# A change to a kernel

A Trainium2 kernel in raw Bass. Each change is traced through the code before it is run; then its result is given, and at the end why.

## The inputs

The reference program's inputs, by name, type and shape:

~~~text
x: float32 [6250, 64]
src: int32 [200000]
dst: int32 [200000]
edge_attr_32: float32 [200000, 32]
edge_type_4: int32 [200000]
L0_gnn_W: float32 [4, 64, 64]
L0_gnn_b: float32 [4, 64]
L0_gnn_w_ih: float32 [192, 64]
L0_gnn_w_hh: float32 [192, 64]
L0_gnn_b_ih: float32 [192]
L0_gnn_b_hh: float32 [192]
L1_gnn_W: float32 [64, 64]
L1_gnn_a: float32 [1, 128]
L3_gnn_u: float32 [16, 1]
L3_gnn_W1: float32 [97, 128]
L3_gnn_b1: float32 [128]
L3_gnn_W2: float32 [128, 64]
L3_gnn_b2: float32 [64]
~~~

## The kernel

This version passes the check below. Parts that the changes do not touch are left out, as marked.

~~~python
import concourse.bass as bass
from concourse import mybir
from contextlib import ExitStack
from itertools import count
from math import prod
F32 = mybir.dt.float32
BF16 = mybir.dt.bfloat16
F16 = mybir.dt.float16
I32 = mybir.dt.int32
ALU = mybir.AluOpType
ACT = mybir.ActivationFunctionType
AX = mybir.AxisListType
P = 128
N = 6250
NB = 49
NP = NB * P
D = 64
FA = 32
KT = 4
STEPS = 4
# ... lines 21 to 28 left out
STR = 4
# ... lines 30 to 39 left out
BT = 8
NBT = EC // BT
MW = NB + P
SC = 16
SRT_W = FA + 1
CH = 7
# ... lines 46 to 49 left out
HALF = 25 * P
# ... lines 51 to 63 left out
def build(nc, x, src, dst, attr, etype, W0, b0, wih, whh, bih, bhh, W1g, a1, u3, W13, b13, W23, b23, out):
# ... lines 65 to 76 left out
    def sems(st, *names):
        made_here = [nc.alloc_semaphore(n) for n in names]
        st.held += made_here
        return made_here
# ... lines 81 to 83 left out
    def sb(st, name, shape, dt=F32):
        return st.enter_context(nc.sbuf_tensor(f"{name}_{next(made)}", shape, dt))
    ps_all = top.enter_context(nc.psum_tensor("ps_all", [P, 8 * 512], F32))
    def bank(b, n=1):
        return ps_all[:, b * 512:(b + n) * 512]
    def along(ap, n):
        p, k = ap.shape
        return ap.rearrange("p (k a) -> p k a", a=1).broadcast_to((p, k, n))
    def across(ap, k):
        p, n = ap.shape
        return ap.rearrange("p (a n) -> p a n", a=1).broadcast_to((p, k, n))
    def later(i, at):
        return not isinstance(i, int) or i >= at
    with top:
        rec_d = nc.dram_tensor("rec_d", (P * W + DUM, 1), I32).ap()
        cnt_d = [nc.dram_tensor(f"cnt{k}_d", (ROWS, 512), F16).ap() for k in range(2)]
        csum_d = nc.dram_tensor("csum_d", (NP, NP), F32).ap()
        xs_d = nc.dram_tensor("xs_d", (XN * P, P), F32).ap()
        srt_d = nc.dram_tensor("srt_d", (ET, SRT_W), F32).ap()
        keys_d = nc.dram_tensor("keys_d", (P, EC), F32).ap()
        pos_d = nc.dram_tensor("pos_d", (P, EC), I32).ap()
        seg_d = nc.dram_tensor("seg_d", (ET, 2 * FA), F32).ap()
        car_d = nc.dram_tensor("car_d", (P, 2 * FA), F32).ap()
        same_d = nc.dram_tensor("same_d", (TW,), F32).ap()
# ... lines 108 to 113 stand in the diff
        ones = sb(top, "ones", [P, P])
        st_src = sb(top, "st_src", [P, NB])
        cn_src = sb(top, "cn_src", [P, NB])
        exT = sb(top, "exT", [1, 3 * P], I32)
        with ExitStack() as rank:
            posI2 = sb(rank, "posI2", [P, EC], I32)
            srcF = sb(rank, "srcF", [P, EC])
            sF = sb(rank, "sF", [P, EC])
            dF = sb(rank, "dF", [P, EC])
            lF = sb(rank, "lF", [P, EC])
            payI = sb(rank, "payI", [P, EC], I32)
            trash = sb(rank, "trash", [P, EC])
            trash2 = sb(rank, "trash2", [P, EC])
            triB = sb(rank, "triB", [P, P])
            identb = sb(rank, "identb", [P, P], BF16)
            S = [sb(rank, f"S{h}", [P, BT, NB], BF16) for h in range(2)]
            M = [sb(rank, f"M{h}", [P, BT, MW], BF16) for h in range(2)]
            base = sb(rank, "base", [NB, MW], I32)
            hist = sb(rank, "hist", [NB, NBT, MW], F16)
            def marks(dve, h, at):
                cols = bass.ds(at, BT)
                dve.tensor_tensor(S[h][:, :, :], across(iota[:, 0:NB], BT), along(sF[:, cols], NB), ALU.is_equal)
                dve.tensor_tensor(M[h][:, :, 0:NB], across(iota[:, 0:NB], BT), along(dF[:, cols], NB), ALU.is_equal)
                return dve.tensor_tensor(M[h][:, :, NB:MW], across(iota[:, :], BT), along(lF[:, cols], P), ALU.is_equal)
            with Phase() as ph:
                (s_c, s_m, s_ld, s_df, s_def, s_v, s_z) = sems(
# ... lines 140 to 151 left out
                def _(pool):
                    pool.memset(srcI[:, :], NODUM).then_inc(s_m, 1)
                    pool.memset(dstI[:, :], NODUM).then_inc(s_m, 1)
                    pool.memset(etI[:, :], 0).then_inc(s_m, 1)
                    pool.iota(iota[:, :], [[1, P]], base=0, channel_multiplier=0,
                              allow_small_or_imprecise_dtypes=True).then_inc(s_c, 1)
                    pool.iota(ioC[:, :], [[1, EC]], base=-TAIL, channel_multiplier=0,
                              allow_small_or_imprecise_dtypes=True).then_inc(s_c, 1)
                    pool.memset(ident[:, :], 0.0).then_inc(s_z, 1)
                    pool.memset(ones[:, :], 1.0).then_inc(s_z, 1)
                    pool.wait_ge(s_z, 2)
                    pool.affine_select(out=ident[:, :], in_=ident[:, :], compare_op=ALU.not_equal, fill=1.0, base=0,
                                       pattern=[[-1, P]], channel_multiplier=1).then_inc(s_c, 1)
                    pool.affine_select(out=tri[:, :], in_=ones[:, :], compare_op=ALU.is_gt, fill=0.0, base=0,
                                       pattern=[[1, P]], channel_multiplier=-1).then_inc(s_c, 1)
                @block.sync
                def _(sp):
                    sp.wait_ge(s_m, 3)
                    for tile, a in ((srcI, src), (dstI, dst), (etI, etype)):
                        sp.dma_start(tile[0:P - 1, :], a[0:(P - 1) * EC].rearrange("(p c) -> p c", c=EC)).then_inc(s_ld, 16)
                        sp.dma_start(tile[P - 1:P, 0:TAIL], a[(P - 1) * EC:E].rearrange("(p c) -> p c", p=1)).then_inc(s_ld, 16)
                    sp.wait_ge(s_df, 2)
                    sp.dma_start(rec_d[0:P * W, :].rearrange("(p w) a -> p (w a)", p=P), dflt[:, :]).then_inc(s_def, 16)
                    for half in range(2):
                        extra = cnt_d[half][XB:ROWS, :].rearrange("(p q) c -> p q c", q=QP)
                        for k in range(XN // 14):
                            sp.dma_start(extra[:, 14 * k:14 * k + 14, :],
                                         zc[0:HP, :].rearrange("p (q c) -> p q c", c=512)).then_inc(s_def, 16)
                    sp.wait_ge(s_def, 16 * (1 + 2 * (XN // 14)))
                @block.vector
                def _(dve):
# ... lines 183 to 185 left out
                    dve.wait_ge(s_c, 4)
                    dve.tensor_copy(identb[:, :], ident[:, :])
                    dve.wait_ge(s_ld, 96)
# ... lines 189 to 201 left out
            with Phase() as ph:
                s_mk = sems(ph, "b_marks0", "b_marks1")
                s_us = sems(ph, "b_used0", "b_used1")
                s_kp = sems(ph, "b_kept0", "b_kept1")
                (s_tick, s_v, s_ps, s_st, s_G, s_oh, s_bt, s_gt, s_tt, s_xo, s_ex, s_xe, s_tab, s_wr, s_c) = sems(
# ... lines 207 to 225 left out
                E1 = sb(ph, "E1", [P, 32, P])
# ... lines 227 to 239 left out
                def _(pool):
                    pool.iota(ioW, [[1, TW]], base=0, channel_multiplier=0,
                              allow_small_or_imprecise_dtypes=True).then_inc(s_c, 1)
                    pool.iota(win[:, :], [[1, 32]], base=0, channel_multiplier=32,
                              allow_small_or_imprecise_dtypes=True).then_inc(s_c, 1)
                    pool.iota(six[:, :], [[1, 1]], base=0, channel_multiplier=1,
                              allow_small_or_imprecise_dtypes=True).then_inc(s_c, 1)
                @block.sync
                def _(sp):
                    sp.wait_ge(s_tab, 1)
                    sp.dma_start(same_d.rearrange("(p c) -> p c", p=P), same[:, :]).then_inc(s_wr, 16)
                    sp.dma_start(dest_d.rearrange("(p c) -> p c", p=P), destI[:, :]).then_inc(s_wr, 16)
                    sp.wait_ge(s_wr, 32)
# ... lines 253 to 361 left out
                def _(pe):
                    def counted(i, h):
# ... lines 364 to 375 left out
                    pe.matmul(psH[0:NB, 200:202], tri[0:NB, 0:NB], rs[:, :], start=True, stop=True,
                              skip_group_check=True).then_inc(s_st, 1)
# ... lines 378 to 385 left out
                    pe.matmul(psH[:, 204:205], tri[:, :], tot[:, :], start=True, stop=True,
                              skip_group_check=True).then_inc(s_xo, 1)
# ... lines 388 to 397 left out
                def _(act):
                    with act.Fori(0, NBT // 2) as i:
                        for h in range(2):
                            act.wait_ge(s_us[h], i + 1)
                            act.sem_inc(s_tick, 1)
                            act.activation(hist[:, bass.ds(i * 2 + h, 1), :].rearrange("s a c -> s (a c)"), psC[h],
                                           ACT.Copy).then_inc(s_kp[h], 1)
                    act.wait_ge(s_bt, 1)
                    for b in range(7):
                        n = 2 if b == 6 else 5
                        cp = act.activation(GT[:, b * 5:b * 5 + n, :], psT[:, b, 0:n * 100].rearrange("p (c k) -> p c k", k=100),
                                            ACT.Copy)
                    cp.then_inc(s_gt, 1)
            with Phase() as ph:
# ... lines 412 to 420 left out
                part = [sb(ph, f"part{k}", [NB, MW], I32) for k in range(2)]
# ... lines 422 to 426 left out
                (lo, hi, rI) = (sb(ph, n, [P, BT], I32) for n in ("lo", "hi", "rI"))
# ... lines 428 to 439 left out
                def _(sp):
                    sp.dma_start(keys_d, srcF[:, :]).then_inc(s_kd, 16)
                    sp.wait_ge(s_pos[3], NBT // 4)
                    sp.dma_start(pos_d, posI2[:, :]).then_inc(s_pd, 16)
                    sp.wait_ge(s_kd, 16)
                    sp.wait_ge(s_pd, 16)
                def column(j):
                    at = (j % 2) * MW
                    return psQ[j // 4][:, (j % 4) // 2, at:at + MW]
                @block.tensor
                def _(pe):
# ... lines 451 to 458 left out
                    def looked(i, b, h, half):
# ... lines 460 to 466 left out
                        for j in range(half * 4, half * 4 + 4):
# ... lines 468 to 470 left out
                            if j < BT - 1:
                                pe.matmul(psH, S[b][:, j, :], M[b][:, j, :], start=False, stop=True,
                                          skip_group_check=True).then_inc(s_hist, 1)
                            pe.matmul(column(j), sT[h][:, j, :], before[:, :], start=True, stop=False, skip_group_check=True)
                            pe.matmul(column(j), sK[h][:, j, :], hi16[h][:, :], start=False, stop=False,
                                      skip_group_check=True)
                            mm = pe.matmul(column(j), Gm[h][:, j, :], M[b][:, j, :], start=False, stop=True,
                                           skip_group_check=True)
# ... lines 479 to 509 left out
                def _(act):
                    def copied(h):
# ... lines 512 to 532 left out
                def _(dve):
# ... lines 534 to 542 left out
                    def read(i, b, half):
                        h = b % 2
                        dve.wait_ge(s_Q, (i * 4 + b) * 2 + half + 1)
                        for j in range(half * 4, half * 4 + 4):
                            q = column(j)
                            to = pq[half][:, j % 4, :]
                            dve.scalar_tensor_tensor(to[:, 0:NB], q[:, 0:NB], 1.0, M[b][:, j, 0:NB], ALU.mult, ALU.mult,
                                                     accum_out=rr[h][:, j, 0:1])
# ... lines 551 to 553 left out
                    def placed(i, b):
                        h = b % 2
                        cols = bass.ds(i * (4 * BT) + b * BT, BT)
# ... lines 557 to 597 left out
                def _(pool):
                    with pool.Fori(0, NBT // 4) as i:
                        for c in range(2):
                            pool.wait_ge(s_pos[2 * c], i + 1)
                            pool.wait_ge(s_pos[2 * c + 1], i + 1)
                            pool.sem_inc(s_tick, 1)
                            for b in (2 * c, 2 * c + 1):
                                for j in range(BT):
                                    pool.indirect_dma_start(rec_d, bass.IndirectOffsetOnAxis(posS[b][:, j:j + 1], 0),
                                                            payS[b][:, j:j + 1], None).then_inc(s_sc[b], 16)
                    for b in range(4):
                        pool.wait_ge(s_sc[b], 16 * BT * (NBT // 4))
        with Phase() as ph:
            s_sd = sems(ph, "d_marks0", "d_marks1")
            s_mk = sems(ph, *(f"d_keys{q}" for q in range(STR)))
            s_mm = sems(ph, *(f"d_counted{q}" for q in range(STR)))
# ... lines 614 to 667 left out
            def _(act):
                def turn(i, u):
                    for q in range(STR):
                        act.wait_ge(s_mm[q], i * 4 + (u + 1))
                        if later(i, 1):
                            act.wait_ge(s_even[q * 4 + u], i * 16)
                            act.wait_ge(s_odd[q * 4 + u], i * 16)
                        act.activation(R[q][u][:, :], ps[q][u % 2], ACT.Copy).then_inc(s_ev[q], 1)
                for u in range(4):
                    turn(0, u)
                with act.Fori(1, IT) as i:
                    for u in range(4):
                        turn(i, u)
# ... lines 681 to 701 left out
            def stores(eng, kind, half, done):
                with eng.Fori(0, IT) as i:
                    to = [nc.values_load_multi_w_load_instructions(
# ... lines 705 to 714 left out
            def _(sp):
                sp.dma_start(rec[:, :], rec_d[0:P * W, :].rearrange("(p w) a -> p (w a)", p=P)).then_inc(s_ld, 16)
                sp.dma_start(smF[:, :], same_d[0:W].rearrange("(a n) -> a n", a=1).broadcast_to((P, W))).then_inc(s_ld, 16)
                sp.dma_start(dsT[:, :], dest_d.rearrange("(a n) -> a n", a=1)).then_inc(s_ld, 16)
                sp.wait_ge(s_ld, 48)
                stores(sp, mybir.EngineType.SP, 0, s_even)
                for k in range(4 * STR):
                    sp.wait_ge(s_even[k], 16 * IT)
                    sp.wait_ge(s_odd[k], 16 * IT)
            @block.gpsimd
            def _(pool):
                pool.iota(ioH[:, :], [[1, 512]], base=0, channel_multiplier=0,
                          allow_small_or_imprecise_dtypes=True).then_inc(s_c, 1)
                pool.wait_ge(s_ld, 48)
                stores(pool, mybir.EngineType.Pool, 1, s_odd)
        X = sb(top, "X", [P, NB, D])
# ... lines 731 to 750 left out
        class Scans:
# ... lines 752 to 760 left out
                self.low = sb(st, "low", [P, 1])
                self.sv = srt_d.rearrange("(p c) w -> p c w", p=P)
                self.gv = seg_d.rearrange("(p c) w -> p (c w)", p=P)
            def pool_first(self, pool):
                pool.dma_start(cur[1:P, 0:1], self.sv[0:P - 1, EC - 1, FA:FA + 1],
                               allow_slow_non_contiguous=True).then_inc(self.s_pv, 16)
# ... lines 767 to 771 left out
            def pool(self, pool):
                lo, hi = self.lo, self.hi
# ... lines 774 to 785 left out
            def first(self, dve, link):
# ... lines 787 to 813 left out
        class Sorted:
# ... lines 815 to 827 left out
            def fetched(self, pool, c, k, full):
                cols = bass.ds(c * SC, SC)
# ... lines 830 to 834 left out
            def more(self, pool, n):
                rows, cols = [nc.values_load_multi_w_load_instructions(
# ... lines 837 to 842 left out
            def pool(self, pool):
                whole = TAIL // SC // 2
                lo, hi = self.lo, self.hi
# ... lines 846 to 889 left out
        with l0:
            H3 = [sb(l0, f"H3{k}", [P, NB, 3 * D], BF16) for k in range(2)]
            AGH = sb(l0, "AGH", [P, NP])
# ... lines 893 to 897 left out
            with Phase() as ph:
# ... lines 899 to 903 left out
                S = sb(ph, "S", [P, NB, 2 * D])
                rest = sb(ph, "rest", [P, NB, D])
                tiles = norm_tiles(ph, "e_")
                psw = bank(0).rearrange("p (k m) -> p k m", k=4)
# ... lines 908 to 912 left out
                def _(pool):
                    pool.memset(raw[:, :, :], 0.0).then_inc(s_z, 1)
                    pool.memset(BK[:, :, :, :], 0.0).then_inc(s_z, 1)
                    pool.memset(X[:, NB - 1, :], 0.0).then_inc(s_z, 1)
                    pool.memset(S[:, :, 0:D], 0.0).then_inc(s_z, 1)
# ... lines 918 to 953 left out
                def _(act):
                    norm_act(act, tiles, s_var, s_dev)
                    act.wait_ge(s_f, 1)
                    act.activation(H3[0][:, :, 0:D], feat, ACT.Copy).then_inc(s_p0, 1)
                    for i in range(NL):
                        act.wait_ge(s_tr, i + 1)
                        act.activation(AGH[:, i * LOT * P:(i + 1) * LOT * P].rearrange("p (k m) -> p k m", m=P),
                                       pst[i % 2][:, 0:LOT, :], ACT.Copy).then_inc(s_cp, 1)
                        if i == 2:
                            act.wait_ge(s_r1, 1)
                            act.activation(H3[0][:, :, D:2 * D], rest[:, :, :], ACT.Copy).then_inc(s_p1, 1)
                @block.vector
                def _(dve):
# ... lines 967 to 974 left out
                    for u in range(2):
                        rows = slice(u * D, (u + 1) * D)
# ... lines 977 to 983 left out
            def gnn_step(st):
                first, final = st == 0, st == STEPS - 1
                lots = {0: (0, 17, None), 1: (17, 34, (0, 56)), 2: (34, 49, (56, XN))}.get(st)
                Hc, Hn = H3[st % 2], H3[(st + 1) % 2]
                with Phase() as ph:
                    t = f"f{st}_"
                    s_ld = sems(ph, *(t + f"load{b}" for b in range(4)))
# ... lines 991 to 995 left out
                    C = [sb(ph, f"C{b}", [P, CH, 2, 512], F16) for b in range(4)]
# ... lines 997 to 1109 left out
                    def _(pool):
                        for y in range(XN // 2):
                            k = y % 2
                            if k == 0:
                                at = nc.values_load_multi_w_load_instructions(
# ... lines 1115 to 1129 left out
                    def _(pe):
                        def counted(y):
# ... lines 1132 to 1202 left out
                        def gates(i, u):
# ... lines 1204 to 1209 left out
                            for k in range(4):
                                to = (psRZ if k < 2 else psN)[D:2 * D, (k % 2) * 256:(k % 2) * 256 + w]
# ... lines 1212 to 1241 left out
                    def _(act):
# ... lines 1243 to 1254 left out
                        def post(i, u):
# ... lines 1256 to 1258 left out
                            hi = slice(D, 2 * D)
# ... lines 1260 to 1273 left out
                            act.activation(RT[hi, 256:256 + w], psRZ[hi, 256:256 + w], ACT.Sigmoid,
                                           bias=gb[hi, 1:2]).then_inc(s_sig, 1)
# ... lines 1276 to 1293 left out
                    def _(dve):
                        link = Chain(dve, s_v)
                        def extra(y):
                            k, e, j = y % 2, y // CH, y % CH
                            if first:
                                dve.wait_ge(s_ld[e % 4], 32 * (e // 4 + 1))
# ... lines 1300 to 1305 left out
                                dve.sem_inc(s_xs, 1)
                            to = nc.values_load_multi_w_load_instructions(
# ... lines 1308 to 1310 left out
                            for u in range(2):
                                at = AGH[0:D, bass.ds(to[u], P)]
# ... lines 1313 to 1316 left out
                            dve.sem_inc(s_xd, 1)
                        if first:
# ... lines 1319 to 1321 left out
                            dve.sem_inc(s_bz, 1)
                        else:
                            dve.wait_ge(s_b, 16)
                        for y in range(XN // 2):
                            extra(y)
                        hi = slice(D, 2 * D)
                        def summed(i, u, ch):
# ... lines 1329 to 1331 left out
                            dve.wait_ge(s_ld[b], n * 32 + 96)
# ... lines 1333 to 1337 left out
                            to = cs[k % 2][:, :, 0:nu, :].rearrange("p s d n -> p (s d) n") if nu == 2 else cs[k % 2][:, :, 0, :]
# ... lines 1339 to 1342 left out
                            dve.sem_inc(s_cs, 1)
                        def agg(i, u):
                            g = i * BODY + u
                            w = pairs(g) * P
                            at = AGH[0:D, bass.ds(g * 256, w)]
                            dve.wait_ge(s_T, g + 1)
                            if first:
# ... lines 1350 to 1352 left out
                                dve.sem_inc(s_bb, 1)
# ... lines 1354 to 1356 left out
                            dve.tensor_tensor(GH[u % 2][0:D, 0:w], psA[0:D, 0:w], at, ALU.add).then_inc(s_agg, 1)
                        def pretanh(i, u):
# ... lines 1359 to 1363 left out
                            dve.tensor_tensor(tt[hi, 0:w], psN[hi, 0:w], tt[hi, 0:w], ALU.add).then_inc(s_tt, 1)
                        def feat_(i, u):
# ... lines 1366 to 1371 left out
                            dve.tensor_tensor(h, tt[hi, 0:w], nn[hi, 0:w], ALU.add).then_inc(s_h, 1)
                        def rest(i, u):
# ... lines 1374 to 1376 left out
                            if final:
                                dve.wait_ge(s_tr, g + 1)
                                dve.tensor_tensor(X[:, blocks, :], psTr[:, 0:nu, D:2 * D], X[:, blocks, :], ALU.add).then_inc(s_p2, 1)
                                return
                            dve.wait_ge(s_p0, g + 1)
                            dve.tensor_tensor(r1[:, 0:nu, :], psTr[:, 0:nu, D:2 * D], Hn[:, blocks, 0:D],
                                              ALU.subtract).then_inc(s_r1, 1)
                            dve.wait_ge(s_p1, g + 1)
                            dve.tensor_tensor(Hn[:, blocks, 2 * D:3 * D], r1[:, 0:nu, :], Hn[:, blocks, D:2 * D],
                                              ALU.subtract).then_inc(s_p2, 1)
# ... lines 1387 to 1392 left out
                        def slot(i, u, prev, on):
# ... lines 1394 to 1401 left out
                            if prev is not None:
                                rest(*prev)
                            side(i, u, 3, on)
                        if scans:
                            scans.first(dve, link)
# ... lines 1407 to 1409 left out
                        post_per = (2 if first else 0) + 1 + 2
                        side_per = 2 * CH if first else 0
                        n0 = link.base + link.n
                        with dve.Fori(1, stop) as i:
                            link.enter(i - 1, BODY * (post_per + (side_per if first else (Scans.PER if final else 0))))
                            for u in range(BODY):
                                slot(i, u, (i, u - 1) if u else (i - 1, BODY - 1), final)
                        link.leave(n0, stop - 1)
                        slot(stop, 0, (stop - 1, BODY - 1), False)
                        agg(stop, 0)
                        pretanh(stop, 0)
                        feat_(stop, 0)
                        rest(stop, 0)
            for st in range(STEPS):
                gnn_step(st)
        with ExitStack() as late:
# ... lines 1426 to 1440 stand in the diff
                psh = [bank(5 + k)[:, 0:LOT * D].rearrange("p (k m) -> p k m", m=D) for k in range(2)]
                block = ph.enter_context(nc.Block())
                @block.gpsimd
                def _(pool):
                    pool.memset(raw[:, :], 0.0).then_inc(s_z, 1)
                    pool.memset(S[:, :, 0:D], 0.0).then_inc(s_z, 1)
                @block.sync
                def _(sp):
# ... lines 1449 to 1458 stand in the diff
                    pe.transpose(psw[:, 0:P], raw[:, :], ident[:, :])
                    pe.matmul(psw[:, 128:128 + 2 * D], ones[0:1, :], ar[:, :], start=True, stop=True).then_inc(s_tp, 1)
                    pe.wait_ge(s_w, 1)
                    pe.wait_ge(s_in, 1)
                    for i in range(NL):
                        if i >= 2:
                            pe.wait_ge(s_c, i - 1)
                        for k in range(LOT):
                            mm = pe.transpose(pst[i % 2][:, k, :], S[:, i * LOT + k, :], ident[:, :])
                        mm.then_inc(s_t, 1)
                        pe.wait_ge(s_c, i + 1)
                        if i >= 2:
                            pe.wait_ge(s_hc, i - 1)
# ... lines 1472 to 1477 stand in the diff
                    for i in range(NL):
                        act.wait_ge(s_t, i + 1)
                        if i >= 2:
                            act.wait_ge(s_h, i - 1)
                        act.activation(stT[:, i % 2, :, :], pst[i % 2][:, 0:LOT, :], ACT.Copy).then_inc(s_c, 1)
                @block.vector
                def _(dve):
                    link = Chain(dve, s_v)
                    norm_dve(dve, link, S[:, :, D:2 * D], tiles, s_var, s_dev)
                    dve.sem_inc(s_in, 1)
                    dve.wait_ge(s_tp, 1)
                    dve.tensor_copy(ab[:, :], psw[:, 128:128 + 2 * D])
                    dve.tensor_copy(Wh[:, :], psw[:, 0:D]).then_inc(s_w, 1)
                    for i in range(NL):
                        dve.wait_ge(s_h, i + 1)
                        dve.tensor_copy(H[:, i * LOT:(i + 1) * LOT, :], psh[i % 2]).then_inc(s_hc, 1)
                    dve.wait_ge(s_hc, NL)
                    t3 = tiles[0]
                    for k in range(2):
# ... lines 1497 to 1511 stand in the diff
                return mm
            def copied_out(act, O):
                for j, (at, n, k) in enumerate(PC):
                    cp = act.activation(O[0:k * D, at:at + n], accs[0:k * D, j, 0:n], ACT.Copy)
                return cp
            def turned_out(pe, O, s_on, s_tn):
                for j in range(25):
                    g = j // 4
                    if j % 4 == 0 and g >= 2:
                        pe.wait_ge(s_on, g - 1)
                    k = P if j < 24 else D
                    mm = pe.transpose(bank(g % 2)[:, (j % 4) * P:(j % 4) * P + k], O[0:k, j * P:(j + 1) * P], ident[0:k, 0:k])
                    if j % 4 == 3 or j == 24:
                        mm.then_inc(s_tn, 1)
            def nodes_out(dve, to, s_tn, s_on):
                for g in range(7):
                    dve.wait_ge(s_tn, g + 1)
                    n = 4 if g < 6 else 1
                    v = bank(g % 2).rearrange("p (k m) -> p k m", m=P)
                    cp = dve.tensor_copy(to[:, g * 4:g * 4 + n, :], v[:, 0:n, 0:D])
                    if n == 4:
                        cp = dve.tensor_copy(to[:, 25 + g * 4:25 + g * 4 + n, :], v[:, 0:n, D:2 * D])
# ... lines 1534 to 1594 stand in the diff
                        dve.tensor_scalar(HD[s % 2][:, :], H[:, s, :], rden[:, 0:1], None, ALU.mult).then_inc(s_hd, 1)
                    largest(0)
                    for s in range(NB):
                        if s + 1 < NB:
                            largest(s + 1)
                        weighted(s)
                    nodes_out(dve, left, s_tn, s_on)
                    dve.tensor_scalar(below, left, 0.0, None, ALU.min).then_inc(s_m, 1)
                    link(dve.scalar_tensor_tensor(X[:, :, :], left, 0.0, X[:, :, :], ALU.max, ALU.add))
                    dve.wait_ge(s_x, 1)
# ... lines 1605 to 1648 stand in the diff
                s_ld = sems(ph, "s_load0", "s_load1", "s_load2")
                (s_v, s_var, s_dev, s_f, s_mm, s_o, s_tn, s_on) = sems(
                    ph, *("s_" + n for n in ("dve", "var", "dev", "feat", "counted", "out", "turned",
                                             "nodes")))
                tiles = norm_tiles(ph, "s_")
                C = [sb(ph, f"C{k}", [P, NP]) for k in range(3)]
                F = sb(ph, "F", [P, NB, D])
                O = sb(ph, "O", [P, HALF])
                scans = Scans(ph, 24, NS)
                block = ph.enter_context(nc.Block())
                @block.gpsimd
                def _(pool):
                    scans.pool(pool)
                @block.sync
                def _(sp):
                    for s in range(NB):
                        if s >= 3:
                            sp.wait_ge(s_mm, s - 2)
                        sp.dma_start(C[s % 3][:, :], csum_d[s * P:(s + 1) * P, :]).then_inc(s_ld[s % 3], 16)
                @block.vector
                def _(dve):
                    link = Chain(dve, s_v)
                    norm_dve(dve, link, F[:, :, :], tiles, s_var, s_dev)
                    dve.sem_inc(s_f, 1)
                    for i in range(2):
                        for u in range(4):
                            for k in range(4):
                                scans.quarter(dve, link, i, u, k)
                    nodes_out(dve, tiles[0], s_tn, s_on)
                    dve.tensor_tensor(X[:, :, :], X[:, :, :], tiles[0][:, :, :], ALU.add)
                @block.scalar
                def _(act):
                    norm_act(act, tiles, s_var, s_dev)
                    act.wait_ge(s_mm, NB)
                    copied_out(act, O).then_inc(s_o, 1)
                @block.tensor
                def _(pe):
                    pe.wait_ge(s_f, 1)
                    for s in range(NB):
                        pe.wait_ge(s_ld[s % 3], 16 * (s // 3 + 1))
                        accumulated(pe, F[:, s, :], C[s % 3], s == 0).then_inc(s_mm, 1)
                    pe.wait_ge(s_o, 1)
                    turned_out(pe, O, s_on, s_tn)
        with Phase() as ph:
            (s_v, s_tail, s_turn, s_row, s_back, s_car, s_id, s_st, s_ld, s_bt, s_b, s_f, s_t, s_c, s_h, s_r, s_o, s_x) = sems(
# ... lines 1694 to 1730 left out
            def _(pool):
                pool.iota(bnd[:, :], [[EC, P]], base=0, channel_multiplier=0,
                          allow_small_or_imprecise_dtypes=True).then_inc(s_st, 1)
                pool.wait_ge(s_id, 1)
                for b in range(NB):
                    pool.indirect_dma_start(sg[:, b, :], None, seg_d,
                                            bass.IndirectOffsetOnAxis(endI[:, b:b + 1], 0)).then_inc(s_g, 16)
                pool.wait_ge(s_car, 16)
                for b in range(NB):
                    pool.indirect_dma_start(cg[:, b, :], None, car_d,
                                            bass.IndirectOffsetOnAxis(rowI[:, b:b + 1], 0)).then_inc(s_k, 16)
            @block.sync
            def _(sp):
                for dst_ap, src_ap in ((w1[:, :], W13[0:K3, :]), (wu[:, :], W13[K3:K3 + 1, :]), (w2[:, :], W23),
                                       (br[:, :], b13.rearrange("(a n) -> a n", a=1)), (ur[:, :], u3[0:1, :]),
                                       (b2r[:, :], b23.rearrange("(a n) -> a n", a=1))):
                    sp.dma_start(dst_ap, src_ap).then_inc(s_ld, 16)
                sp.wait_ge(s_back, 2)
                sp.dma_start(car_d, carS[:, :]).then_inc(s_car, 16)
                sp.wait_ge(s_car, 16)
            @block.vector
            def _(dve):
# ... lines 1753 to 1755 left out
                dve.tensor_copy(contE[:, :], whole[:, 0:1].broadcast_to((P, 2 * FA))).then_inc(s_tail, 1)
# ... lines 1757 to 1773 left out
                dve.sem_inc(s_row, 1)
# ... lines 1775 to 1828 left out
            def _(act):
                act.wait_ge(s_b, 1)
                for i in range(NL):
                    act.wait_ge(s_t, i + 1)
                    act.activation(stT[:, :, :], pst[0:K3, 0:LOT, :], ACT.Copy).then_inc(s_c, 1)
                    act.wait_ge(s_h, i + 1)
                    act.activation(hd[:, :, :], psh[:, 0:LOT, :], ACT.Relu, bias=b1c[:, 0:1]).then_inc(s_r, 1)
# ... lines 1836 to 1839 left out
            def _(sp):
                sp.dma_start(out[0:(NB - 1) * P, :].rearrange("(b p) f -> p b f", p=P), X[:, 0:NB - 1, :]).then_inc(s_out, 16)
                sp.dma_start(out[(NB - 1) * P:N, :], X[0:N - (NB - 1) * P, NB - 1, :]).then_inc(s_out, 16)
                sp.wait_ge(s_out, 32)
# ... lines 1844 to 1860 left out
~~~

## The check

Each version is built for the chip and then run in the instruction-level simulator with its race detector on. The run must end, and the outputs must be finite and agree with the reference within bounds. A version can fail by a data race, a semaphore race, a deadlock, NaN or inf, wrong values, a read of memory that it has not written, or a refusal by the build. The simulator fills memory that was never written with NaN and refuses most reads of bytes that still belong to an earlier tile. The race detector takes semaphore waits and drains, with what follows from them, as order. Queue order serves between TensorE's matmuls and transposes, except in the row-tile case below; on another engine it does not order a compute instruction's write after an earlier compute instruction's read, whatever the distance. It also counts as data races, when nothing orders them, two engines on one PSUM bank and 32-partition quadrant, reads included; two matmuls from different row tiles of one tiling mode into one bank and quadrant; and two Pool instructions in which different Q7 cores both read or both write the same 16 partitions, the cores being counted from each operand's start partition. A wait on an engine's compute instruction covers its earlier compute instructions. Most reads of SBUF or PSUM bytes last written under another tensor's name are refused, padding included.

## Change 1, to the kernel above

~~~diff
--- before.py
+++ after.py
@@ -108,6 +108,7 @@
         dest_d = nc.dram_tensor("dest_d", (TW,), I32).ap()
         base_d = nc.dram_tensor("base_d", (D, NP), F32).ap()
         dot_d = nc.dram_tensor("dot_d", (NP,), F32).ap()
+        dot3_d = nc.dram_tensor("dot3_d", (3, NP), BF16).ap()
         iota = sb(top, "iota", [P, P])
         ident = sb(top, "ident", [P, P])
         tri = sb(top, "tri", [P, P])
@@ -1426,15 +1427,18 @@
             H = sb(late, "H", [P, NB, D])
             a_s = sb(late, "a_s", [P, 2, NB])
             with Phase() as ph:
-                (s_ld, s_z, s_v, s_var, s_dev, s_tp, s_w, s_in, s_t, s_c, s_h, s_hc, s_dt, s_dot) = sems(
+                (s_ld, s_z, s_v, s_var, s_dev, s_tp, s_w, s_in, s_t, s_c, s_h, s_hc, s_dt, s_row, s_cut, s_dot) = sems(
                     ph, *("l_" + n for n in ("load", "zero", "dve", "var", "dev", "turned", "weights", "staged", "turned2",
-                                             "sbuf", "products", "copied", "dots", "dotsout")))
+                                             "sbuf", "products", "copied", "dots", "dotrows", "dotparts", "dotsout")))
                 S = sb(ph, "S", [P, NB, 2 * D])
                 raw = sb(ph, "raw", [P, 2 * D])
                 ar = sb(ph, "ar", [1, 2 * D])
                 ab = sb(ph, "ab", [P, 2 * D])
                 Wh = sb(ph, "Wh", [P, D])
                 stT = sb(ph, "stT", [P, 2, LOT, P])
+                row = sb(ph, "row", [NB, P])
+                rest = [sb(ph, f"rest{k}", [NB, P]) for k in range(3)]
+                cut = sb(ph, "cut", [NB, 3, P], BF16)
                 tiles = norm_tiles(ph, "l_")
                 psw = bank(0)
                 pst = [bank(1 + 2 * k, 2).rearrange("p (k m) -> p k m", m=P) for k in range(2)]
@@ -1449,10 +1453,10 @@
                     sp.wait_ge(s_z, 2)
                     sp.dma_start(raw[0:D, D:2 * D], W1g).then_inc(s_ld, 16)
                     sp.dma_start(ar[:, :], a1).then_inc(s_ld, 16)
-                    sp.wait_ge(s_dt, 1)
-                    sp.dma_start(dot_d.rearrange("(b p) -> p b", p=P), a_s[:, 1, :],
-                                 allow_slow_non_contiguous=True).then_inc(s_dot, 16)
-                    sp.wait_ge(s_dot, 16)
+                    sp.wait_ge(s_cut, 1)
+                    sp.dma_start(dot_d.rearrange("(b p) -> b p", p=P), row[:, :]).then_inc(s_dot, 16)
+                    sp.dma_start(dot3_d.rearrange("k (b p) -> b k p", p=P), cut[:, :, :]).then_inc(s_dot, 16)
+                    sp.wait_ge(s_dot, 32)
                 @block.tensor
                 def _(pe):
                     pe.wait_ge(s_ld, 32)
@@ -1472,6 +1476,8 @@
                         for k in range(LOT):
                             mm = pe.matmul(psh[i % 2][:, k, :], stT[:, i % 2, k, :], Wh[:, :], start=True, stop=True)
                         mm.then_inc(s_h, 1)
+                    pe.wait_ge(s_dt, 1)
+                    pe.transpose(psw[0:NB, 0:P], a_s[:, 1, :], ident[:, :]).then_inc(s_row, 1)
                 @block.scalar
                 def _(act):
                     norm_act(act, tiles, s_var, s_dev)
@@ -1497,15 +1503,19 @@
                         link(dve.tensor_tensor(t3[:, :, :], H[:, :, :], across(ab[:, k * D:(k + 1) * D], NB), ALU.mult))
                         link(dve.tensor_reduce(a_s[:, k, :], t3[:, :, :], AX.X, ALU.add))
                     dve.sem_inc(s_dt, 1)
+                    dve.wait_ge(s_row, 1)
+                    link(dve.tensor_copy(row[:, :], psw[0:NB, 0:P]))
+                    link(dve.tensor_scalar(rest[0][:, :], row[:, :], 0.2, None, ALU.mult))
+                    for k in range(3):
+                        link(dve.tensor_copy(cut[:, k, :], rest[k][:, :]))
+                        if k < 2:
+                            link(dve.tensor_tensor(rest[k + 1][:, :], rest[k][:, :], cut[:, k, :], ALU.subtract))
+                    dve.sem_inc(s_cut, 1)
             PC = [(j * 512, 512, 2) for j in range(6)] + [(6 * 512, P, 1)]
-            EP = [(j * 256, 256, 2) for j in range(12)] + [(12 * 256, P, 1)]
-            NPC = len(EP)
             accs = bank(0, 7).rearrange("p (b n) -> p b n", b=7)
-            def piece(tile, j):
-                at, n, k = EP[j]
-                return tile[:, :].rearrange("p (h n) -> p h n", h=2)[:, 0:k, at:at + n]
-            def accumulated(pe, lhsT, tile, first):
-                for j, (at, n, k) in enumerate(PC):
+            def accumulated(pe, lhsT, tile, first, lo=0, hi=7):
+                for j in range(lo, min(hi, 7)):
+                    at, n, k = PC[j]
                     for h in range(k):
                         mm = pe.matmul(accs[h * D:(h + 1) * D, j, 0:n], lhsT, tile[:, h * HALF + at:h * HALF + at + n],
                                        start=first, stop=True, skip_group_check=True)
@@ -1534,61 +1544,73 @@
                     cp.then_inc(s_on, 1)
                 dve.wait_ge(s_on, 7)
             with Phase() as ph:
-                s_ld = sems(ph, "n_load0", "n_load1", "n_load2")
-                (s_rd, s_v, s_b, s_a, s_u, s_e, s_pr, s_hd, s_mm, s_m, s_x, s_o, s_tn, s_on) = sems(
-                    ph, *("n_" + n for n in ("dots", "dve", "biases", "sizes", "leaky", "exp", "weighted", "scaled", "counted",
+                s_ld = sems(ph, *(f"n_load{k}" for k in range(4)))
+                (s_rd, s_v, s_b, s_r, s_u, s_e, s_pr, s_hd, s_mm, s_m, s_x, s_o, s_tn, s_on) = sems(
+                    ph, *("n_" + n for n in ("dots", "dve", "biases", "positive", "leaky", "exp", "weighted", "scaled", "counted",
                                              "below", "elu", "out", "turned", "nodes")))
-                ad = sb(ph, "ad", [P, 2 * HALF])
-                C = [sb(ph, f"C{k}", [P, 2 * HALF]) for k in range(3)]
-                T = [sb(ph, f"T{k}", [P, 2 * HALF]) for k in range(2)]
-                E1 = [sb(ph, f"E1{k}", [P, 2, 256]) for k in range(3)]
-                E2 = [sb(ph, f"E2{k}", [P, 2, 256]) for k in range(3)]
-                low, md, e1, lk, den1, rden = (sb(ph, n, [P, 1]) for n in ("low", "md", "e1", "lk", "den1", "rden"))
+                ad = sb(ph, "ad", [P, NP])
+                C = [sb(ph, f"C{k}", [P, NP]) for k in range(4)]
+                L = [sb(ph, f"L{k}", [P, NP]) for k in range(2)]
+                low, md, e1, lk, den1, rden, least = (sb(ph, n, [P, 1]) for n in ("low", "md", "e1", "lk", "den1", "rden", "least"))
                 as1 = sb(ph, "as1", [P, NB])
-                as2 = sb(ph, "as2", [P, NB])
+                as8 = sb(ph, "as8", [P, NB])
+                ad3 = sb(ph, "ad3", [67, 2304], BF16)
+                ones3 = sb(ph, "ones3", [67, P], BF16)
                 bias = [sb(ph, f"bias{k}", [P, 1]) for k in range(2)]
-                den = sb(ph, "den", [P, NPC])
+                den = sb(ph, "den", [P, 2])
                 HD = [sb(ph, f"HD{k}", [P, D]) for k in range(2)]
-                O = T[0]
-                left = T[1][:, 0:NB * D].rearrange("p (b f) -> p b f", f=D)
-                below = C[0][:, 0:NB * D].rearrange("p (b f) -> p b f", f=D)
+                O = C[1]
+                left = L[0][:, 0:NB * D].rearrange("p (b f) -> p b f", f=D)
+                below = L[1][:, 0:NB * D].rearrange("p (b f) -> p b f", f=D)
+                room = (bank(6)[:, P:512], bank(7))
+                NU, MID = 14, 3072
+                parts = (slice(0, MID), slice(MID, NP))
+                def piece(k):
+                    at = k // 2 * 896 + k % 2 * 384
+                    return slice(at, at + (512 if k % 2 else 384))
+                def parts3(k):
+                    g, at = k // 5, piece(k // 5 * 5).start
+                    return slice(32 * g, 32 * g + 3), slice(piece(k).start - at, piece(k).stop - at)
                 block = ph.enter_context(nc.Block())
                 @block.sync
                 def _(sp):
-                    sp.dma_start(ad[:, 0:NP], dot_d.rearrange("(a n) -> a n", a=1).broadcast_to((P, NP))).then_inc(s_rd, 16)
+                    sp.dma_start(ad[:, :], dot_d.rearrange("(a n) -> a n", a=1).broadcast_to((P, NP))).then_inc(s_rd, 16)
+                    for g in range(3):
+                        at, to = piece(5 * g).start, piece(min(5 * g + 4, NU - 1)).stop
+                        sp.dma_start(ad3[32 * g:32 * g + 3, 0:to - at], dot3_d[:, at:to]).then_inc(s_rd, 16)
                     for s in range(NB):
-                        if s >= 3:
-                            sp.wait_ge(s_mm, s - 2)
-                        sp.dma_start(C[s % 3][:, 0:NP], csum_d[s * P:(s + 1) * P, :]).then_inc(s_ld[s % 3], 16)
+                        if s >= 4:
+                            sp.wait_ge(s_mm, s - 3)
+                        sp.dma_start(C[s % 4][:, :], csum_d[s * P:(s + 1) * P, :]).then_inc(s_ld[s % 4], 16)
                 @block.vector
                 def _(dve):
                     link = Chain(dve, s_v)
-                    dve.wait_ge(s_rd, 16)
-                    link(dve.tensor_reduce(low[:, :], ad[:, 0:NP], AX.X, ALU.min))
-                    dve.tensor_scalar(ad[:, 0:NP], ad[:, 0:NP], low[:, 0:1], None, ALU.subtract)
+                    dve.memset(ones3[:, :], 1.0)
+                    link(dve.memset(least[:, :], 0.5))
+                    dve.wait_ge(s_rd, 64)
+                    link(dve.tensor_reduce(low[:, :], ad[:, :], AX.X, ALU.min))
+                    dve.tensor_scalar(ad[:, :], ad[:, :], low[:, 0:1], None, ALU.subtract)
                     link(dve.tensor_scalar(as1[:, :], a_s[:, 0, :], low[:, 0:1], None, ALU.add))
-                    link(dve.tensor_scalar(as2[:, :], as1[:, :], 2.0 / 3.0, None, ALU.mult))
+                    link(dve.tensor_scalar(as8[:, :], as1[:, :], 0.8, None, ALU.mult))
                     def largest(s):
-                        t = T[s % 2][:, 0:NP]
-                        dve.wait_ge(s_ld[s % 3], 16 * (s // 3 + 1))
+                        t = L[s % 2][:, :]
+                        dve.wait_ge(s_ld[s % 4], 16 * (s // 4 + 1))
                         if s >= 2:
-                            dve.wait_ge(s_e, NPC * (s - 1))
-                        link(dve.scalar_tensor_tensor(t, C[s % 3][:, 0:NP], 1.0, ad[:, 0:NP], ALU.min, ALU.mult))
+                            dve.wait_ge(s_pr, 2 * (s - 1))
+                        link(dve.scalar_tensor_tensor(t, C[s % 4][:, :], 1.0, ad[:, :], ALU.min, ALU.mult))
                         link(dve.tensor_reduce(md[:, :], t, AX.X, ALU.max))
-                        link(dve.tensor_tensor(e1[:, :], md[:, :], as1[:, s:s + 1], ALU.add))
-                        link(dve.scalar_tensor_tensor(lk[:, :], e1[:, :], 0.2, e1[:, :], ALU.mult, ALU.max))
-                        dve.scalar_tensor_tensor(bias[s % 2][:, :], as1[:, s:s + 1], 0.6, lk[:, :], ALU.mult,
-                                                 ALU.subtract).then_inc(s_b, 1)
+                        link(dve.tensor_scalar(e1[:, :], md[:, :], as1[:, s:s + 1], -1.0, ALU.add, ALU.mult))
+                        link(dve.scalar_tensor_tensor(lk[:, :], e1[:, :], 0.2, e1[:, :], ALU.mult, ALU.min))
+                        dve.scalar_tensor_tensor(bias[s % 2][:, :], a_s[:, 0, s:s + 1], 0.2, lk[:, :], ALU.mult,
+                                                 ALU.add).then_inc(s_b, 1)
                     def weighted(s):
-                        for j, (at, n, k) in enumerate(EP):
-                            i = s * NPC + j
-                            c = piece(C[s % 3], j)
-                            dve.wait_ge(s_e, i + 1)
-                            dve.scalar_tensor_tensor(c, E1[i % 3][:, 0:k, 0:n], 1.0, c, ALU.mult, ALU.mult,
-                                                     accum_out=den[:, j:j + 1]).then_inc(s_pr, 1)
-                        dve.wait_ge(s_pr, (s + 1) * NPC)
-                        link(dve.tensor_reduce(den1[:, :], den[:, :], AX.X, ALU.add))
-                        link(dve.tensor_scalar(den1[:, :], den1[:, :], 0.5, None, ALU.max))
+                        for k, part in enumerate(parts):
+                            c = C[s % 4][:, part]
+                            dve.wait_ge(s_e, s * NU + NU // 2 * (k + 1))
+                            dve.scalar_tensor_tensor(c, L[s % 2][:, part], 1.0, c, ALU.min, ALU.mult,
+                                                     accum_out=den[:, k:k + 1]).then_inc(s_pr, 1)
+                        dve.wait_ge(s_pr, 2 * s + 2)
+                        link(dve.scalar_tensor_tensor(den1[:, :], den[:, 0:1], den[:, 1:2], least[:, :], ALU.add, ALU.max))
                         link(dve.reciprocal(rden[:, :], den1[:, :]))
                         if s >= 2:
                             dve.wait_ge(s_mm, s - 1)
@@ -1605,44 +1627,45 @@
                     dve.scalar_tensor_tensor(X[:, :, :], below, -1.0, X[:, :, :], ALU.add, ALU.add)
                 @block.scalar
                 def _(act):
-                    def sized(i):
-                        s, j = divmod(i, NPC)
-                        t = piece(T[s % 2], j)
-                        at, n, k = EP[j]
-                        if j == 0:
+                    def positive(n):
+                        s, k = divmod(n, NU)
+                        if k == 0:
                             act.wait_ge(s_b, s + 1)
-                        if i >= 3:
-                            act.wait_ge(s_pr, i - 2)
-                        act.activation(E2[i % 3][:, 0:k, 0:n], t, ACT.Abs, bias=as2[:, s:s + 1],
-                                       scale=2.0 / 3.0).then_inc(s_a, 1)
-                    def powered(i):
-                        s, j = divmod(i, NPC)
-                        at, n, k = EP[j]
-                        act.wait_ge(s_u, i + 1)
-                        act.activation(E1[i % 3][:, 0:k, 0:n], E1[i % 3][:, 0:k, 0:n], ACT.Exp, bias=bias[s % 2][:, 0:1],
-                                       scale=0.6).then_inc(s_e, 1)
-                    for i in range(NB * NPC + 2):
-                        if i < NB * NPC:
-                            sized(i)
-                        if i >= 2:
-                            powered(i - 2)
+                        if n >= 2:
+                            act.wait_ge(s_e, n - 1)
+                        act.activation(room[k % 2], ad[:, piece(k)], ACT.Relu, bias=as8[:, s:s + 1],
+                                       scale=0.8).then_inc(s_r, 1)
+                    def powered(n):
+                        s, k = divmod(n, NU)
+                        act.wait_ge(s_u, n + 1)
+                        act.activation(L[s % 2][:, piece(k)], room[k % 2], ACT.Exp,
+                                       bias=bias[s % 2][:, 0:1]).then_inc(s_e, 1)
+                    for n in range(NB * NU):
+                        if n % NU == 0:
+                            positive(n)
+                        if n % NU < NU - 1:
+                            positive(n + 1)
+                        powered(n)
                     act.wait_ge(s_mm, NB)
                     copied_out(act, O).then_inc(s_o, 1)
                     act.wait_ge(s_m, 1)
                     act.activation(below, below, ACT.Exp).then_inc(s_x, 1)
-                @block.gpsimd
-                def _(pool):
-                    for s in range(NB):
-                        for j, (at, n, k) in enumerate(EP):
-                            i = s * NPC + j
-                            pool.wait_ge(s_a, i + 1)
-                            pool.tensor_tensor(E1[i % 3][:, 0:k, 0:n], piece(T[s % 2], j), E2[i % 3][:, 0:k, 0:n],
-                                               ALU.add).then_inc(s_u, 1)
                 @block.tensor
                 def _(pe):
-                    for s in range(NB):
-                        pe.wait_ge(s_hd, s + 1)
-                        accumulated(pe, HD[s % 2][:, :], C[s % 3], s == 0).then_inc(s_mm, 1)
+                    for s in range(NB + 1):
+                        for k in range(NU):
+                            if s < NB:
+                                pe.wait_ge(s_r, s * NU + k + 1)
+                                rows, cols = parts3(k)
+                                pe.matmul(room[k % 2], ones3[rows, :], ad3[rows, cols], start=False, stop=True,
+                                          skip_group_check=True).then_inc(s_u, 1)
+                            if s and k >= NU // 2:
+                                if k == NU // 2:
+                                    pe.wait_ge(s_hd, s)
+                                j = k - NU // 2
+                                mm = accumulated(pe, HD[(s - 1) % 2][:, :], C[(s - 1) % 4], s == 1, j, j + 1)
+                        if s:
+                            mm.then_inc(s_mm, 1)
                     pe.wait_ge(s_o, 1)
                     turned_out(pe, O, s_on, s_tn)
             with Phase() as ph:
~~~

### Trace

1. Hunks in order.
 - A new DRAM tensor `dot3_d` (3, NP) in BF16.
 - First `late` phase: semaphores `s_row` and `s_cut`; tiles `row`, `rest`, `cut`; `sp` waits `s_cut` and stores twice (`s_dot` 32).
 - PE adds a transpose into `psw[0:NB, 0:P]` (bank 0). DVE copies it out and cuts it into three bf16 parts.
 - `EP`, `NPC` and the old `piece` go; `accumulated` gains `lo, hi`.
 - Second `late` phase: four `C`, two `L`, `ad3`, `ones3`, and `room` = bank 6 columns 128..511 and bank 7. New `piece` and `parts3`. The `s_a`/Pool path goes and `s_r` comes.
 - ACT writes `room`, PE adds into it with `start=False`, ACT exponentiates it into `L`. PE interleaves `accumulated` for block s-1 at k = 7..13.

2. Dot rows. `a_s[:, 1, :]` is [128, 49], so the transpose gives [49, 128] in bank 0. Earlier users of bank 0 are the `ab` and `Wh` copies, which precede `dve.sem_inc(s_dt, 1)` with linked operations between. DVE reads `psw` after `s_row`. Each `rest[k]`, `cut[:, k]` pair is chained with `link`, and `s_cut` follows. `sp` waits 32 on `s_dot` after two stores, so both DRAM tensors are written before the phase ends. Three bf16 parts of 0.2·row carry about fp32 precision. This closes.

3. Does `ad3` fit? `piece(k)` starts at k//2·896 + k%2·384, with length 384 or 512. Group 0 spans 0..2176, group 1 spans 2176..4480 (2304 wide, the tile's width), and group 2 spans 4480..6272. `parts3(13)` gives rows 64:67, columns 1280..1792. Four loads make 64, matching `dve.wait_ge(s_rd, 64)`. PE reaches its first read through `s_r`, which follows `s_b`, which follows that DVE wait; `ones3` is covered the same way. Operands start at partitions 0, 32 and 64, which are legal row tile positions.

4. Row tiles in one bank: k=4 uses rows 0:3 into bank 6 and k=6 uses rows 32:35 into bank 6. PE k=6 waits `s_r` 7; `positive(6)` waits `s_e` 5, so `powered(4)` is done, and that waited `s_u` 5, which is the k=4 matmul. Semaphores order the two.

5. Arithmetic. `as8` = 0.8(as+low) and `ad` has low removed, so Relu gives 0.8·max(0, as+ad). PE is meant to add 0.2·ad, and the bias adds 0.2·as minus the largest leaky value. The identity leaky(e) = 0.8 relu(e) + 0.2 e holds, provided that PE adds rather than overwrites.

6. Slots and counts. `largest(s)` waits `s_pr` 2(s-1), so `weighted(s-2)` has finished with `L[s%2]`. `weighted(s)`, k=0, waits `s_e` 14s+7; pieces 0..6 end at 2688+384 = 3072 = `MID`. For k=1 it waits 14s+14. `sp` reloads `C[s%4]` after `s_mm` s-3, which covers block s-4. PE in trip s waits `s_hd` s, and DVE reaches `weighted(s-1)` using `s_e` values from trip s-1 only. `weighted(s)` needs `s_mm` s-1, given in trip s-1. No cycle appears. In the last trip, s=49, only `accumulated` runs, for block 48, and `s_mm` reaches 49.

7. Does adding into `room` find its written-bits set? The Trainium skill's PSUM page says that ScalarE writes do not touch the bits, and that a matmul with the first flag clears the whole 2 KiB bank on its quadrants.
 The phase before writes bank 6 as `psh[1]` with one `start=True` matmul per 64-column slot, so only the last slot keeps its bits.
 At s=0, k=0 the `start=False` matmul on `room[0]` would therefore overwrite most of columns 128..511, losing the Relu term.
 Later, at s=1, k=13, `accumulated` with j=6 and `start=True` clears bank 6 on partitions 0..63, so s=2, k=0 overwrites there again. That makes wrong weights for those pieces, a fault in values.

8. Bank 6 has two users: `accs[0:64, 6, 0:128]` (j=6) and `room[0]`. What orders them at s=1, k=13?
 - ACT at n=26 (k=12) issues `positive(27)`, then `powered(26)`, which reads `room[0]`, bank 6, all partitions.
 - PE at k=13 does `pe.wait_ge(s_r, 28)`, which `positive(27)` satisfies. It issues the bank 7 matmul, then `accumulated(..., j, j + 1)` with j=6 into bank 6, partitions 0..63.
 - `powered(26)` follows `positive(27)` on ACT, so `s_r` 28 does not cover it. PE never waits on `s_e` here; the only other wait, `s_hd` 1 at k=7, concerns block 0.
 
 So PE's write of bank 6, quadrants 0 and 1, is unordered against ACT's read of the same bank and quadrants. The columns differ (0..127 against 128..511), but the conflict goes by bank and quadrant. By timing they also lie close: ACT's 384-column Exp runs beside a 512-column matmul followed by the j=6 matmul.

9. The same bank at the turn of a trip: after `powered(27)` ACT runs `positive(28)`, writing `room[0]`. It waits `s_b` 3 and `s_e` 27. `powered(27)` waited `s_u` 28, the matmul before j=6, and j=6 signals only `s_mm`. `s_b` 3 comes from `largest(2)`, which does not wait for it. This is a second unordered pair on bank 6, and it repeats in later trips.

10. Space: the large tiles are 7·25088 = 175616; X and H add 25088, `ad3` 4608, `ones3` 256, `HD` 512, as1 and as8 392, a_s 392, the four square constants 2048, st_src/cn_src 392, exT 1536, small columns 44. That is 210884 bytes against about 208 KiB. Lines 731 to 750 are left out and may hold more top tiles, so the total cannot be formed.

11. The end: `O = C[1]` last held block 45, and `copied_out` waits `s_mm` 49. `left` and `below` sit in `L[0]` and `L[1]` after all of `weighted`. Nothing else is open there.

12. Weighing: the bank 6 conflict in step 8 is unordered on every schedule and is reached at s=1, during the run. The lost accumulation in step 7 begins earlier but shows only when outputs are compared. A space refusal is possible but rests on unseen lines. The forecast is a data race reported on PSUM bank 6 between the PE's j=6 matmul and ACT's access to `room[0]`.

Verdict before the run: it fails with a data race (chance of passing: 4 in 100).

### Result

The version failed with a data race.

~~~text
PsumBankConflict: PSUM bank conflict (core 0): PE WRITE(ps_all) and the earlier Activation READ(ps_all) both use PSUM bank 6, partitions 0-31, and nothing orders them: the earlier instruction is Activation instruction #7110 and engine PE is only synchronized with Activation instructions through #7109.
Prior Instruction I-47214 : ACT Activation wait:S[n_leaky]>=27 out=[dt.float32@L1_277_set+5376:[[6272, 128], [1, 384]]] in=[dt.float32@ps_all_set+3200:[[4096, 128], [1, 384]], dt.float32@bias1_290_set:[[1, 128], [1, 1]], 1, 0] func=ActivationFunctionType.Exp  update:S[n_exp]++1
Current Instruction I-49977 :  PE Matmult out=[dt.float32@ps_all_set+3072:[[4096, 64], [1, 128]]] in=[dt.float32@C0_272_set+3072:[[6272, 128], [1, 128]], dt.float32@HD0_292_set:[[64, 128], [1, 64]]] start_tensor_calc=True stop_tensor_calc=True tile_size=(128, 64) tile_position=(0, 0)  update:S[n_counted]++1
~~~

## Trying a fix

Step 8: Activation #7110 waits `n_leaky` 27, so it is `powered(26)` reading `room[0]`; PE's knowledge ends at #7109, `positive(27)`, when `j=6` writes `ps_all` column 3072. A repair must order both directions (step 9) and mend step 7's written bits, which share bank 6.

~~~diff
--- before.py
+++ after.py
@@ -1632,4 +1632,8 @@
                         if k == 0:
                             act.wait_ge(s_b, s + 1)
+                            if s == 0:
+                                act.wait_ge(s_u, 1)
+                            if s >= 2:
+                                act.wait_ge(s_mm, s - 1)
                         if n >= 2:
                             act.wait_ge(s_e, n - 1)
@@ -1638,5 +1642,5 @@
                     def powered(n):
                         s, k = divmod(n, NU)
-                        act.wait_ge(s_u, n + 1)
+                        act.wait_ge(s_u, n + 2)
                         act.activation(L[s % 2][:, piece(k)], room[k % 2], ACT.Exp,
                                        bias=bias[s % 2][:, 0:1]).then_inc(s_e, 1)
@@ -1653,4 +1657,10 @@
                 @block.tensor
                 def _(pe):
+                    pe.wait_ge(s_b, 1)
+                    for k in range(2):
+                        rows, cols = parts3(k)
+                        mm = pe.matmul(room[k], ones3[rows, :], ad3[rows, cols], start=True, stop=True,
+                                       skip_group_check=True)
+                    mm.then_inc(s_u, 1)
                     for s in range(NB + 1):
                         for k in range(NU):
@@ -1664,5 +1674,7 @@
                                     pe.wait_ge(s_hd, s)
                                 j = k - NU // 2
-                                mm = accumulated(pe, HD[(s - 1) % 2][:, :], C[(s - 1) % 4], s == 1, j, j + 1)
+                                if j == 6:
+                                    pe.wait_ge(s_e, min(s * NU + NU - 1, NB * NU))
+                                mm = accumulated(pe, HD[(s - 1) % 2][:, :], C[(s - 1) % 4], s == 1 and j < 6, j, j + 1)
                         if s:
                             mm.then_inc(s_mm, 1)
~~~

`s_e` puts `j=6` after the last read of `room[0]`; `s_mm` puts the next block's first Relu after `j=6`. Two seed matmuls set the bits of both rooms and clear columns 0..127 of bank 6, so `j=6` can start without clearing. The seed shifts `s_u` by one, and `min` caps the last trip at 686. No wait depends on a later block. The accuracy of the new exponent remains the main risk. Chance of passing: 85 in 100.

The patched version passed the check.

The run confirms that the build, the race detector and the bounds accept the patched version, which was not run on a chip. The patch cures the conflict with an order in each direction. It gives up overlap: from block 2 on, a block's first Relu waits for the previous trip's j=6, and j=6 waits for the last read of `room[0]`. The last writer of bank 7 before this phase stands in left-out lines, so the printed code does not show whether `room[1]` needed its seed.

The try's sentence "No wait depends on a later block" does not hold: in trip `s`, `j=6` adds block `s-1` and, before the last trip, waits for an Exp of block `s`. This makes no cycle, because that Exp needs only PE work that is issued before this `j=6`.

## Why change 1 failed

The deciding rule comes from the check: two engines on one PSUM bank and 32-partition quadrant need an order, reads included and whatever the columns. Before the change the loop used SBUF for its ACT work, so in this phase ACT met bank 6 only in `copied_out`, after `act.wait_ge(s_mm, NB)`.

A chip would be harmed wherever the two overlap (not run): the Trainium skill's PSUM page says that a TensorE write against a ScalarE access in one bank and quadrant raises an error and mostly gives the reader wrong data, even at disjoint columns.

The trace in hindsight. Step 8 decided it and holds, down to the instruction that `s_r` 28 does not cover. Step 9's second pair holds too; `act.wait_ge(s_mm, s - 1)` closes it in the patched version.

Step 7's lost addition follows from the PSUM page, and the seed with `s == 1 and j < 6` answers it. The failing run stopped at the conflict before any outputs were compared, so whether the loss would have passed the bounds is not shown.

Step 10's doubt about space rested on left-out lines; the message shows that the build went through, which settles it.

To carry over. When a change puts a scratch area into the unused columns of a PSUM bank that another accumulation still writes, list every pair of accesses by different engines by bank and quadrant, and check in each direction that a wait covers the other engine's last access there, read or write, not only an instruction issued before it.
